# A change to a kernel

A Trainium2 kernel in raw Bass. Each change is traced through the code before it is run; then its result is given, and at the end why.

## The inputs

From the reference program:

~~~python
kernel_name = 'mk_dlrm_tower_d1_rec_r8_1a7abc'
~~~

The reference program's inputs, by name, type and shape:

~~~text
dense_ctx: float32 [512, 16]
ids: int32 [512, 39]
tbl_0: float32 [12500, 16]
tbl_1: float32 [12500, 16]
tbl_2: float32 [1250, 16]
tbl_3: float32 [1250, 16]
tbl_4: float32 [1000, 16]
tbl_5: float32 [1000, 16]
tbl_6: float32 [1250, 16]
tbl_7: float32 [125000, 16]
tbl_8: float32 [12500, 16]
tbl_9: float32 [1250, 16]
tbl_10: float32 [1250, 16]
tbl_11: float32 [1000, 16]
tbl_12: float32 [1250, 16]
tbl_13: float32 [1250, 16]
tbl_14: float32 [125000, 16]
tbl_15: float32 [1000, 16]
tbl_16: float32 [12500, 16]
tbl_17: float32 [1250, 16]
tbl_18: float32 [1250, 16]
tbl_19: float32 [125000, 16]
tbl_20: float32 [125000, 16]
tbl_21: float32 [1250, 16]
tbl_22: float32 [12500, 16]
tbl_23: float32 [12500, 16]
tbl_24: float32 [125000, 16]
tbl_25: float32 [12500, 16]
tbl_26: float32 [12500, 16]
tbl_27: float32 [12500, 16]
tbl_28: float32 [1250, 16]
tbl_29: float32 [125000, 16]
tbl_30: float32 [12500, 16]
tbl_31: float32 [125000, 16]
tbl_32: float32 [1000, 16]
tbl_33: float32 [1000, 16]
tbl_34: float32 [125000, 16]
tbl_35: float32 [1250, 16]
tbl_36: float32 [125000, 16]
tbl_37: float32 [125000, 16]
tbl_38: float32 [12500, 16]
W_top1: float32 [400, 512]
b_top1: float32 [512]
W_top2: float32 [512, 256]
b_top2: float32 [256]
W_top3: float32 [256, 1]
L0_rec_W0: float32 [128, 1521]
L0_rec_b0: float32 [128]
L0_rec_W1: float32 [128, 4992]
L0_rec_b1: float32 [128]
L0_rec_W2: float32 [128, 4992]
L0_rec_b2: float32 [128]
~~~

## The kernel

This version passes the check below.

~~~python
from contextlib import ExitStack
import numpy as np
import concourse.bass as bass
from concourse import mybir
F32 = mybir.dt.float32
F32R = mybir.dt.float32r
I32 = mybir.dt.int32
U32 = mybir.dt.uint32
ALU = mybir.AluOpType
ACT = mybir.ActivationFunctionType
AX = mybir.AxisListType
P = 128
B, F, D, H = 512, 39, 16, 128
FI, FO = 4, -(-F // 4)
FP = FI * FO
F1 = F + 1
CB = P // FI
COLS = CB * D
CHUNKS = B // CB
GB = P // D
GROUPS = CB // GB
R0 = F + 1
K0 = 3 * R0
T0 = (F // 2 + 1 + 2) // 3
COPIES = -(-(2 * R0 + F + 3 * T0) // F)
HID1, HID2, DENSE = 512, 256, 16
XT = 4
W1_PARTS = 3
C_FI, C_B, C_MASK = 0, FI, FI + CB
C_ID = C_MASK + GB
C_ALL = C_ID + P
JB = 4
OWNERS = "ADADAADADA"
BLOCKS = len(OWNERS)
HALF = BLOCKS // 2
NA, ND = OWNERS.count("A"), OWNERS.count("D")
NA0, ND0 = OWNERS[:HALF].count("A"), OWNERS[:HALF].count("D")
YA, YD = 4, 2
assert NA * GROUPS % YA == 0 and ND * GROUPS % YD == 0 and JB * BLOCKS >= F > JB * (BLOCKS - 1)
CHAINS = 2
STEPS = JB * ND
S_HALF = JB * NA0
S_CHAIN = F - STEPS
S_SUM = S_CHAIN + CHAINS
SLOTS = S_SUM + 1
L0_TILES, L0_PRODS = 4, 2
L0_AFTER = ((0, 3), (0, 8), (1, 3), (1, 8), (2, 3), (2, 8), (3, 1))
L0_AFTER_0 = ((1, 3), (1, 6), (1, 9), (2, 2), (2, 5), (2, 8), (3, 1))
LAY_AFTER, X0T_AFTER, G_AFTER = (0, 1), (1, 1), 6
DIAG_AFTER = {0: 0, 2: 1, 4: 2, 6: 3}
def lay_group(prev):
    return 0 if prev else 1
def fields_of(q):
    return range(JB * q, min(JB * q + JB, F))
def slot_of(q):
    return JB * OWNERS[:q].count("A")
def uses_before(i, ring, x):
    if i >= ring:
        return T0 * x + i - ring + 1
    return 0 if isinstance(x, int) and x == 0 else T0 * (x - 1) + range(i, T0, ring)[-1] + 1
def wait_done(engine, semaphore, count):
    if not (isinstance(count, int) and count <= 0):
        engine.wait_ge(semaphore, count)
def build(nc, a):
    ctx = ExitStack()
    with ctx:
        def sb(name, shape, dt=F32):
            return ctx.enter_context(nc.sbuf_tensor(name, shape, dt))
        def ps(name, shape=(P, 512), dt=F32):
            return ctx.enter_context(nc.psum_tensor(name, list(shape), dt))
        def sem(name):
            return ctx.enter_context(nc.semaphore(name))
        const = sb("const", [P, C_ALL])
        rows = sb("rows", [P, CHUNKS, FO], I32)
        first_row = sb("first_row", [P, FO], I32)
        emb = sb("emb", [P, 2, FO * D])
        wide = sb("wide", [P, D, FP])
        x0 = sb("x0", [FP, COLS])
        x0t = sb("x0t", [P, XT, GROUPS * F1])
        w0 = sb("w0", [K0, T0, H])
        w1h = sb("w1h", [P, F * H], F32R)
        w1l = sb("w1l", [P, F * H], F32R)
        w2 = sb("w2", [P, F, H])
        x0a = sb("x0a", [K0, COLS])
        tiles = sb("tiles", [K0, L0_TILES, COLS])
        prod0 = sb("prod0", [K0, L0_PRODS, COLS])
        x1 = sb("x1", [P, COLS])
        x1h = sb("x1h", [P, COLS], F32R)
        x1l = sb("x1l", [P, COLS], F32R)
        prods = sb("prods", [P, H, SLOTS])
        b1 = sb("b1", [P, H])
        chain = sb("chain", [P, CHAINS, H])
        x2t = sb("x2t", [P, GROUPS, H])
        diag = sb("diag", [P, 2, GB, F1])
        gram = sb("gram", [P, F1, B])
        z = sb("z", [P, 2, B])
        wt3 = sb("wt3", [P, HID2 // P])
        bias = sb("bias", [P, 2])
        bias2d = sb("bias2d", [P, 1])
        bt1 = sb("bt1", [P, HID1 // P])
        bt2 = sb("bt2", [P, HID2 // P])
        y = sb("y", [1, B])
        w0ab = gram[0:K0, 0:4, :].rearrange("p j b -> p (j b)")[:, 0:2 * T0 * H].rearrange("p (i n) -> p i n", i=2)
        after = prods[:, :, :].rearrange("p h s -> p (h s)")
        assert SLOTS * H >= 2 * HID1 + HID1 // P * HID2
        wt1 = after[:, 0:2 * HID1].rearrange("p (i n) -> p i n", i=2)
        wt2 = after[:, 2 * HID1:2 * HID1 + HID1 // P * HID2].rearrange("p (i n) -> p i n", i=HID1 // P)
        wt1_0, wt1d, dense = x1[:, :], x0a[0:DENSE, :], tiles[0:DENSE, 0, :]
        h1, h2 = gram[:, 0:4, :], gram[:, 4:6, :]
        scratch = nc.dram_tensor("x0_rows", (CHUNKS, COPIES * F, COLS), F32, kind="Internal").ap()
        acc0, misc = ps("acc0"), ps("misc")
        ya = [ps(f"ya{i}") for i in range(YA)]
        yd = [ps(f"yd{i}") for i in range(YD)]
        ids_in, const_in, w0_in, w1_in, w2_in = (sem(n) for n in ("ids_in", "const_in", "w0_in", "w1_in", "w2_in"))
        bias_in, mlp0_in, mlp_in, out_done = sem("bias_in"), sem("mlp0_in"), sem("mlp_in"), sem("out_done")
        gathered = [sem(f"gathered{i}") for i in range(2)]
        tile_in = [sem(f"tile_in{i}") for i in range(L0_TILES)]
        bias2d_ready = sem("bias2d_ready")
        w0_ready = sem("w0_ready")
        w1h_ready, w1_split = sem("w1h_ready"), sem("w1_split")
        rows_ready = sem("rows_ready")
        ones_ready = sem("ones_ready")
        wide_ready = sem("wide_ready")
        lay_done, x0_ready = sem("lay_done"), sem("x0_ready")
        scratch_in = sem("scratch_in")
        x0a_in = sem("x0a_in")
        prod0_ready, l0_done = sem("prod0_ready"), sem("l0_done")
        x1_ready = sem("x1_ready")
        x1h_front, x1h_back = sem("x1h_front"), sem("x1h_back")
        x1_front, x1_back = sem("x1_front"), sem("x1_back")
        z_sums = sem("z_sums")
        ya_ready, yd_ready = sem("ya_ready"), sem("yd_ready")
        ya_used, yd_used = sem("ya_used"), sem("yd_used")
        sums_done = sem("sums_done")
        x0t_done, x0t_ready = sem("x0t_done"), sem("x0t_ready")
        diag_ready = sem("diag_ready")
        g_done, g_ready = sem("g_done"), sem("g_ready")
        tail_mm, tail_act = sem("tail_mm"), sem("tail_act")
        FRONT, BACK = slice(0, (GROUPS - 1) * P), slice((GROUPS - 1) * P, COLS)
        def chunk_rows(c):
            return scratch[bass.ds(c, 1), :, :].rearrange("c r n -> (c r) n")
        def turned(c):
            return x0t[:, bass.ds(c & (XT - 1), 1), :].rearrange("p c n -> p (c n)")
        def w1_part(i):
            return slice(i * F // W1_PARTS * H, (i + 1) * F // W1_PARTS * H)
        def multiply0(engine, x, i):
            if i == 0:
                engine.wait_ge(x0a_in, 3 * 16 * (x + 1))
            slot = i % L0_TILES
            engine.wait_ge(tile_in[slot], 16 * (x * len(range(slot, T0, L0_TILES)) + i // L0_TILES + 1))
            wait_done(engine, l0_done, uses_before(i, L0_PRODS, x))
            engine.tensor_tensor(prod0[:, i % L0_PRODS, :], tiles[:, slot, :], x0a[:, :],
                                 ALU.mult).then_inc(prod0_ready, 1)
        hid, hid2 = (acc0, ya[0], ya[1], ya[2]), (yd[1], ya[3])
        block = ctx.enter_context(nc.Block())
        @block.sync
        def _(sp):
            def load_layer0(x):
                ready, free = 16 * (x + 1), T0 * x
                if not isinstance(x, int):
                    free = sp.to_reg(free)
                sp.wait_ge(scratch_in, ready)
                wait_done(sp, prod0_ready, free)
                for u in range(3):
                    sp.dma_start(x0a[u * R0:(u + 1) * R0, :], chunk_rows(x)[0:R0, :]).then_inc(x0a_in, 16)
                for i in range(T0):
                    wait_done(sp, prod0_ready, uses_before(i, L0_TILES, x))
                    sp.dma_start(tiles[:, i % L0_TILES, :],
                                 chunk_rows(x)[3 * i:3 * i + K0, :]).then_inc(tile_in[i % L0_TILES], 16)
            sp.dma_start(rows[:, :, :], a["ids"]).then_inc(ids_in, 16)
            sp.dma_start(first_row[:, :], a["first_row"]).then_inc(ids_in, 16)
            sp.dma_start(const[:, :], a["const"]).then_inc(const_in, 16)
            sp.dma_start(w0ab, a["w0ab"]).then_inc(w0_in, 16)
            for i, name in enumerate(("b0", "b2")):
                sp.dma_start(bias[:, i:i + 1], a[name].rearrange("(p o) -> p o", o=1)).then_inc(bias_in, 16)
            sp.dma_start(b1[:, :], a["b1"].rearrange("(o h) -> o h", o=1).to_broadcast([P, H])
                         ).then_inc(bias_in, 16)
            sp.dma_start(w2[:, :, :], a["w1"]).then_inc(w1_in, 16)
            load_layer0(0)
            load_layer0(1)
            sp.wait_ge(w1_split, W1_PARTS)
            sp.dma_start(w2[:, :, :], a["w2"]).then_inc(w2_in, 16)
            with sp.Fori(2, CHUNKS) as x:
                load_layer0(x)
            sp.dma_start(wt3[:, :], a["w_top3"]).then_inc(mlp_in, 16)
            sp.dma_start(bt1[:, :], a["b_top1"]).then_inc(mlp_in, 16)
            sp.dma_start(bt2[:, :], a["b_top2"]).then_inc(mlp_in, 16)
            sp.wait_ge(prod0_ready, T0 * CHUNKS)
            sp.dma_start(wt1d, a["W_top1"][3 * H:, :]).then_inc(mlp0_in, 16)
            sp.dma_start(dense, a["dense_t"]).then_inc(mlp0_in, 16)
            sp.wait_ge(x1_back, CHUNKS)
            sp.wait_ge(z_sums, CHUNKS)
            sp.dma_start(wt1_0, a["W_top1"][0:H, :]).then_inc(mlp0_in, 16)
            sp.wait_ge(sums_done, 2 * GROUPS * CHUNKS)
            sp.dma_start(wt1, a["W_top1"][H:3 * H, :].rearrange("(i p) n -> p i n", p=P)).then_inc(mlp_in, 16)
            sp.dma_start(wt2, a["W_top2"].rearrange("(i p) n -> p i n", p=P)).then_inc(mlp_in, 16)
            sp.wait_ge(tail_act, 8)
            sp.dma_start(a["out"].rearrange("b o -> o b"), y[:, :]).then_inc(out_done, 16)
            sp.wait_ge(out_done, 16)
        @block.gpsimd
        def _(pool):
            def gather(c, fo_range):
                wait_done(pool, wide_ready, c - 1)
                for fo in fo_range:
                    pool.indirect_dma_start(
                        emb[:, c % 2, fo * D:(fo + 1) * D], None, a["tables"],
                        bass.IndirectOffsetOnAxis(ap=rows[:, c, fo:fo + 1].bitcast(U32), axis=0),
                    ).then_inc(gathered[c % 2], 16)
            def widen(c):
                pool.wait_ge(gathered[c % 2], 16 * FO * (c // 2 + 1))
                if c:
                    pool.wait_ge(lay_done, c)
                e = emb[:, c % 2, :].rearrange("p (f d o) -> p d f o", d=D, o=1).to_broadcast([P, D, FO, FI])
                mask = const[:, C_FI:C_FI + FI].rearrange("p (d f o) -> p d f o", d=1, f=1)
                pool.tensor_tensor(wide[:, :, :].rearrange("p d (f o) -> p d f o", o=FI), e,
                                   mask.to_broadcast([P, D, FO, FI]), ALU.mult).then_inc(wide_ready, 1)
            def block_diagonal(c, g):
                n = GROUPS * c + g
                pool.wait_ge(x0t_ready, c + 1)
                wait_done(pool, g_done, n - 1)
                row = x0t[:, c % XT, g * F1:(g + 1) * F1].rearrange("p (o j) -> p o j", o=1)
                mask = const[:, C_MASK:C_MASK + GB].rearrange("p (b o) -> p b o", o=1)
                pool.tensor_tensor(diag[:, n % 2, :, :], row.to_broadcast([P, GB, F1]),
                                   mask.to_broadcast([P, GB, F1]), ALU.mult).then_inc(diag_ready, 1)
            pool.wait_ge(ids_in, 2 * 16)
            base = first_row[:, :].rearrange("p (o f) -> p o f", o=1).to_broadcast([P, CHUNKS, FO])
            pool.tensor_tensor(rows[:, :, :], rows[:, :, :], base, ALU.add).then_inc(rows_ready, 1)
            pool.wait_ge(rows_ready, 1)
            gather(0, range(FO))
            gather(1, range(1))
            pool.memset(x0t[:, :, :].rearrange("p c (g j) -> p (c g) j", j=F1)[:, :, F:F1], 1.0).then_inc(ones_ready, 1)
            pool.wait_ge(const_in, 16)
            pool.wait_ge(ones_ready, 1)
            widen(0)
            gather(1, range(1, FO))
            gather(2, range(2))
            widen(1)
            gather(2, range(2, FO))
            for c in range(CHUNKS):
                if c + 2 < CHUNKS:
                    widen(c + 2)
                for i in range(T0):
                    if c + 1 < CHUNKS:
                        multiply0(pool, c + 1, i)
                    if i in DIAG_AFTER:
                        block_diagonal(c, DIAG_AFTER[i])
                    if c + 3 < CHUNKS and 2 * i < FO:
                        gather(c + 3, range(2 * i, 2 * i + 2))
        @block.tensor
        def _(pe):
            def lay_out(c):
                pe.wait_ge(wide_ready, c + 1)
                for d in range(D):
                    mm = pe.matmul(misc[0:FP, d * CB:(d + 1) * CB], wide[:, d, :], const[:, C_B:C_B + CB],
                                   start=True, stop=True)
                mm.then_inc(lay_done, 1)
            def turn_x0(c):
                for g in range(GROUPS):
                    mm = pe.transpose(misc[:, g * F:(g + 1) * F], x0[0:F, g * P:(g + 1) * P],
                                      const[0:F, C_ID:C_ID + F])
                mm.then_inc(x0t_done, 1)
            def layer0(x, i):
                pe.wait_ge(prod0_ready, T0 * x + i + 1)
                if i == 0:
                    wait_done(pe, x1_ready, x)
                pe.matmul(acc0[:, :], w0[:, i, :], prod0[:, i % L0_PRODS, :],
                          start=(i == 0), stop=(i == T0 - 1)).then_inc(l0_done, 1)
            def gram_group(n, g):
                pe.wait_ge(sums_done, 2 * n + 2)
                pe.wait_ge(diag_ready, n + 1)
                wait_done(pe, g_ready, n)
                pe.matmul(misc[:, 0:GB * F1], x2t[:, g, :],
                          diag[:, g % 2, :, :].rearrange("p b j -> p (b j)"),
                          start=True, stop=True).then_inc(g_done, 1)
            def layer1_block(n, g, q):
                k = OWNERS[:q].count(OWNERS[q])
                if OWNERS[q] == "A":
                    out, ready = ya[(NA * g + k) % YA], ya_ready
                    wait_done(pe, ya_used, NA * n + k - YA + 1)
                else:
                    out, ready = yd[(ND * g + k) % YD], yd_ready
                    wait_done(pe, yd_used, JB * (ND * n + k - YD + 1))
                fields = fields_of(q)
                cols = slice(fields[0] * H, (fields[-1] + 1) * H)
                xs, out = slice(g * P, (g + 1) * P), out[:, 0:len(fields) * H]
                pe.matmul(out, x1h[:, xs], w1h[:, cols], start=True, stop=False)
                pe.matmul(out, x1h[:, xs], w1l[:, cols], start=False, stop=False)
                pe.matmul(out, x1l[:, xs], w1h[:, cols], start=False, stop=True).then_inc(ready, 1)
            def chunk(c, prev, nxt, lay):
                l0_after, late = L0_AFTER if prev else L0_AFTER_0, lay_group(prev)
                lay_after = LAY_AFTER[0] + late, LAY_AFTER[1]
                x0t_after = X0T_AFTER[0] + late, X0T_AFTER[1]
                for g in range(GROUPS):
                    if g == 0:
                        pe.wait_ge(x1_front, c + 1)
                    if g == GROUPS - 1:
                        pe.wait_ge(x1_back, c + 1)
                    for q in range(BLOCKS):
                        if lay and (g, q) == x0t_after:
                            pe.wait_ge(x0_ready, c + 3)
                            wait_done(pe, g_ready, GROUPS * c + late)
                        layer1_block(GROUPS * c + g, g, q)
                        if nxt and (g, q) in l0_after:
                            layer0(c + 1, l0_after.index((g, q)))
                        if lay and (g, q) == lay_after:
                            pe.wait_ge(x0t_ready, c + 2)
                            wait_done(pe, g_ready, GROUPS * c + late - 1)
                            lay_out(c + 2)
                        if lay and (g, q) == x0t_after:
                            turn_x0(c + 2)
                        if q == G_AFTER and (g or prev):
                            if lay and late <= g < late + 2:
                                pe.wait_ge((x0_ready, x0t_ready)[g - late], c + 3)
                            gram_group(GROUPS * c + g - 1, (g - 1) % GROUPS)
            pe.wait_ge(const_in, 16)
            lay_out(0)
            pe.wait_ge(x0_ready, 1)
            turn_x0(0)
            pe.wait_ge(w0_ready, 1)
            for i in range(T0):
                layer0(0, i)
            pe.wait_ge(x0t_ready, 1)
            lay_out(1)
            pe.wait_ge(x0_ready, 2)
            turn_x0(1)
            pe.wait_ge(w1_split, W1_PARTS)
            chunk(0, False, True, True)
            with pe.Fori(1, CHUNKS - 2) as c:
                chunk(c, True, True, True)
            chunk(CHUNKS - 2, True, True, False)
            chunk(CHUNKS - 1, True, False, False)
            def hidden1_early(m):
                cols = slice(m * P, (m + 1) * P)
                pe.matmul(hid[m][:, :], wt1_0[:, cols], z[:, 0, :], start=True, stop=False)
                pe.matmul(hid[m][:, :], wt1d[:, cols], dense, start=False, stop=False)
            pe.wait_ge(mlp0_in, 3 * 16)
            pe.wait_ge(z_sums, CHUNKS)
            hidden1_early(0)
            pe.wait_ge(ya_used, NA * GROUPS * CHUNKS - 2)
            hidden1_early(1)
            pe.wait_ge(ya_used, NA * GROUPS * CHUNKS)
            hidden1_early(2)
            hidden1_early(3)
            gram_group(GROUPS * CHUNKS - 1, GROUPS - 1)
            l2 = yd[0]
            pe.wait_ge(w2_in, 16)
            pe.wait_ge(g_ready, GROUPS * CHUNKS)
            for j in range(F):
                mm = pe.matmul(l2[:, :], w2[:, j, :], gram[:, j, :], start=(j == 0), stop=(j == F - 1))
            mm.then_inc(tail_mm, 1)
            pe.wait_ge(mlp_in, 5 * 16)
            for m, out in enumerate(hid):
                pe.matmul(out[:, :], wt1[:, 0, m * P:(m + 1) * P], gram[:, F, :], start=False, stop=False)
            pe.wait_ge(tail_act, 1)
            for m, out in enumerate(hid):
                pe.matmul(out[:, :], wt1[:, 1, m * P:(m + 1) * P], z[:, 1, :],
                          start=False, stop=True).then_inc(tail_mm, 1)
            for i in range(HID1 // P):
                pe.wait_ge(tail_act, 2 + i)
                for m, out in enumerate(hid2):
                    mm = pe.matmul(out[:, :], wt2[:, i, m * P:(m + 1) * P], h1[:, i, :],
                                   start=(i == 0), stop=(i == HID1 // P - 1))
                    if i == HID1 // P - 1:
                        mm.then_inc(tail_mm, 1)
            for i in range(HID2 // P):
                pe.wait_ge(tail_act, 6 + i)
                mm = pe.matmul(l2[0:1, :], wt3[:, i:i + 1], h2[:, i, :],
                               start=(i == 0), stop=(i == HID2 // P - 1))
            mm.then_inc(tail_mm, 1)
        @block.vector
        def _(dve):
            def multiply_add(c, g, q):
                n, k = GROUPS * c + g, OWNERS[:q].count("D")
                dve.wait_ge(yd_ready, ND * n + k + 1)
                for i, j in enumerate(fields_of(q)):
                    step = JB * k + i
                    wait_done(dve, yd_used, STEPS * n + step - CHAINS + 1)
                    product = yd[(ND * g + k) % YD][:, i * H:(i + 1) * H]
                    x = turned(c)[:, g * F1 + j:g * F1 + j + 1]
                    run = chain[:, step % CHAINS, :]
                    if step == STEPS - CHAINS:
                        wait_done(dve, sums_done, 2 * n)
                    out = run if step < STEPS - CHAINS else prods[:, :, S_CHAIN + step % CHAINS]
                    if step == 1:
                        dve.tensor_scalar(out, product, x, None, ALU.mult).then_inc(yd_used, 1)
                    else:
                        dve.scalar_tensor_tensor(out, product, x, run if step else b1[:, :],
                                                 ALU.mult, ALU.add).then_inc(yd_used, 1)
            def sum_half(c, g, half):
                n = GROUPS * c + g
                dve.wait_ge(ya_used, NA * n + (NA if half else NA0))
                if half:
                    dve.wait_ge(yd_used, STEPS * (n + 1))
                    dve.wait_ge(sums_done, 2 * n + 1)
                    wait_done(dve, g_done, n - GROUPS + 1)
                    src, out = prods[:, :, S_HALF:SLOTS], x2t[:, g, :]
                else:
                    wait_done(dve, sums_done, 2 * n)
                    src, out = prods[:, :, 0:S_HALF], prods[:, :, S_SUM]
                dve.tensor_reduce(out, src, AX.X, ALU.add).then_inc(sums_done, 1)
            def split_x1(c, cols, high, done):
                dve.wait_ge(high, c + 1)
                dve.tensor_tensor(x1l[:, cols], x1[:, cols], x1h[:, cols].bitcast(F32),
                                  ALU.subtract).then_inc(done, 1)
            def sum_dims(c):
                dve.tensor_reduce(z[:, 0, bass.ds(c * CB, CB)].rearrange("p (g b) -> p g b", g=GROUPS),
                                  x1[:, :].rearrange("p (g d b) -> p g b d", g=GROUPS, d=D), AX.X,
                                  ALU.add).then_inc(z_sums, 1)
            def chunk(c, prev, nxt):
                for g in range(GROUPS):
                    for half in range(2):
                        own = [q for q in range(half * HALF, (half + 1) * HALF) if OWNERS[q] == "D"]
                        for q in own:
                            multiply_add(c, g, q)
                            if q != own[0]:
                                continue
                            if nxt and (g, half) == (GROUPS - 1, 1):
                                split_x1(c + 1, FRONT, x1h_front, x1_front)
                            if (g, half) == (0, 0):
                                split_x1(c, BACK, x1h_back, x1_back)
                            if half:
                                sum_half(c, g, 0)
                            elif g:
                                sum_half(c, g - 1, 1)
                            elif prev:
                                sum_half(c - 1, GROUPS - 1, 1)
                            if (g, half) == (1, 0):
                                sum_dims(c)
            dve.wait_ge(w0_in, 16)
            dve.tensor_tensor(w0[:, :, :].rearrange("p s h -> p (s h)"), w0ab[:, 0], w0ab[:, 1],
                              ALU.add).then_inc(w0_ready, 1)
            w1 = w2[:, :, :].rearrange("p j h -> p (j h)")
            for i in range(W1_PARTS):
                dve.wait_ge(w1h_ready, i + 1)
                dve.tensor_tensor(w1l[:, w1_part(i)], w1[:, w1_part(i)], w1h[:, w1_part(i)].bitcast(F32),
                                  ALU.subtract).then_inc(w1_split, 1)
            for i in range(T0):
                multiply0(dve, 0, i)
            dve.wait_ge(bias_in, 3 * 16)
            split_x1(0, FRONT, x1h_front, x1_front)
            chunk(0, False, True)
            with dve.Fori(1, CHUNKS - 1) as c:
                chunk(c, True, True)
            chunk(CHUNKS - 1, True, False)
            sum_half(CHUNKS - 1, GROUPS - 1, 1)
        @block.scalar
        def _(act):
            def evacuate_layout(c):
                act.wait_ge(lay_done, c + 1)
                wait_done(act, x0t_done, c)
                wait_done(act, scratch_in, 16 * c)
                act.activation(x0[:, :].rearrange("p (g d b) -> p g d b", g=GROUPS, d=D),
                               misc[0:FP, :].rearrange("p (d g b) -> p g d b", d=D, b=GB),
                               ACT.Copy).then_inc(x0_ready, 1)
                act.wait_ge(x0_ready, c + 1)
                act.dma_start(chunk_rows(c).rearrange("(u j) n -> j u n", u=COPIES),
                              x0[0:F, :].rearrange("p (u n) -> p u n", u=1).to_broadcast([F, COPIES, COLS]),
                              ).then_inc(scratch_in, 16)
            def evacuate_x0t(c):
                act.wait_ge(x0t_done, c + 1)
                act.activation(turned(c).rearrange("p (g j) -> p g j", j=F1)[:, :, 0:F],
                               misc[:, 0:GROUPS * F].rearrange("p (g j) -> p g j", j=F),
                               ACT.Copy).then_inc(x0t_ready, 1)
            def evacuate_x1(c):
                act.wait_ge(l0_done, T0 * (c + 1))
                wait_done(act, z_sums, c)
                act.activation(x1[:, :], acc0[:, :], ACT.Identity, bias=bias[:, 0:1]).then_inc(x1_ready, 1)
                act.wait_ge(x1_ready, c + 1)
                act.activation(x1h[:, FRONT], x1[:, FRONT], ACT.Copy).then_inc(x1h_front, 1)
            def split_back(c):
                wait_done(act, ya_ready, NA * GROUPS * c)
                act.activation(x1h[:, BACK], x1[:, BACK], ACT.Copy).then_inc(x1h_back, 1)
            def evacuate_gram(n):
                act.wait_ge(g_done, n + 1)
                act.activation(gram[:, :, bass.ds(n * GB, GB)],
                               misc[:, 0:GB * F1].rearrange("p (b j) -> p j b", b=GB),
                               ACT.Copy).then_inc(g_ready, 1)
            def multiply(c, g, q):
                n, k = GROUPS * c + g, OWNERS[:q].count("A")
                act.wait_ge(ya_ready, NA * n + k + 1)
                if k in (0, NA0):
                    wait_done(act, sums_done, 2 * n + (1 if k else 0) - 1)
                for i, j in enumerate(fields_of(q)):
                    mm = act.activation(prods[:, :, slot_of(q) + i], ya[(NA * g + k) % YA][:, i * H:(i + 1) * H], ACT.Copy,
                                        scale=turned(c)[:, g * F1 + j:g * F1 + j + 1])
                mm.then_inc(ya_used, 1)
            def chunk(c, prev, nxt, lay):
                split_back(c)
                for g in range(GROUPS):
                    for q in range(BLOCKS):
                        if OWNERS[q] == "A":
                            multiply(c, g, q)
                        if lay and (g, q) == (LAY_AFTER[0] + lay_group(prev), LAY_AFTER[1] + 2):
                            evacuate_layout(c + 2)
                        if lay and (g, q) == (X0T_AFTER[0] + lay_group(prev), X0T_AFTER[1] + 2):
                            evacuate_x0t(c + 2)
                        if q == G_AFTER + 1 and (g or prev):
                            evacuate_gram(GROUPS * c + g - 1)
                        if nxt and (g, q) == (L0_AFTER[-1][0], L0_AFTER[-1][1] - 1):
                            evacuate_x1(c + 1)
            act.wait_ge(bias_in, 3 * 16)
            act.mul(bias2d[:, :], bias[:, 1:2], float(D)).then_inc(bias2d_ready, 1)
            evacuate_layout(0)
            evacuate_x0t(0)
            act.wait_ge(w1_in, 16)
            w1 = w2[:, :, :].rearrange("p j h -> p (j h)")
            for i in range(W1_PARTS):
                act.activation(w1h[:, w1_part(i)], w1[:, w1_part(i)], ACT.Copy).then_inc(w1h_ready, 1)
            evacuate_x1(0)
            evacuate_layout(1)
            evacuate_x0t(1)
            chunk(0, False, True, True)
            with act.Fori(1, CHUNKS - 2) as c:
                chunk(c, True, True, True)
            chunk(CHUNKS - 2, True, True, False)
            chunk(CHUNKS - 1, True, False, False)
            evacuate_gram(GROUPS * CHUNKS - 1)
            act.wait_ge(tail_mm, 1)
            act.wait_ge(bias2d_ready, 1)
            act.activation(z[:, 1, :], yd[0][:, :], ACT.Identity, bias=bias2d[:, 0:1]).then_inc(tail_act, 1)
            act.wait_ge(mlp_in, 5 * 16)
            for m, src in enumerate(hid):
                act.wait_ge(tail_mm, 2 + m)
                act.activation(h1[:, m, :], src[:, :], ACT.Relu, bias=bt1[:, m:m + 1]).then_inc(tail_act, 1)
            for m, src in enumerate(hid2):
                act.wait_ge(tail_mm, 6 + m)
                act.activation(h2[:, m, :], src[:, :], ACT.Relu, bias=bt2[:, m:m + 1]).then_inc(tail_act, 1)
            act.wait_ge(tail_mm, 8)
            act.activation(y[:, :], yd[0][0:1, :], ACT.Copy).then_inc(tail_act, 1)
def constants():
    pack = np.zeros((P, C_ALL), np.float32)
    for row in range(P):
        pack[row, C_FI + row // CB] = 1.0
        pack[row, C_B + row % CB] = 1.0
        pack[row, C_MASK + row % GB] = 1.0
        pack[row, C_ID + row] = 1.0
    return pack
def layer0_layout(w):
    w = w.reshape(H, F, F)
    pair = np.zeros((K0, 2, T0, H), np.float32)
    i = np.arange(F)
    for tile in range(T0):
        for u in range(3):
            shift = 3 * tile + u
            if shift > F // 2:
                continue
            pair[R0 * u:R0 * u + F, 0, tile] = w[:, i, (i + shift) % F].T
            if shift:
                pair[R0 * u:R0 * u + F, 1, tile] = w[:, (i + shift) % F, i].T
    return pair.reshape(K0, 2, T0 * H)
def kernel(**inputs):
    import concourse.bacc as bacc
    from concourse.bass_utils import run_bass_kernel_spmd
    def host(name):
        return np.ascontiguousarray(np.asarray(inputs[name]))
    tables = [host(f"tbl_{f}") for f in range(F)]
    starts = np.cumsum([0] + [len(t) for t in tables])
    field = np.minimum(np.arange(FP), F - 1).reshape(FO, FI)
    arrays = {
        "tables": np.concatenate(tables),
        "ids": host("ids").reshape(CHUNKS, CB, F)[:, :, field].transpose(3, 1, 0, 2).reshape(P, CHUNKS, FO),
        "first_row": np.repeat(starts[field.T].astype(np.int32), CB, axis=0),
        "const": constants(),
        "w0ab": layer0_layout(host("L0_rec_W0")),
        "w1": host("L0_rec_W1").reshape(H, F, H).transpose(2, 1, 0),
        "w2": host("L0_rec_W2").reshape(H, F, H).transpose(2, 1, 0),
        "b0": host("L0_rec_b0"), "b1": host("L0_rec_b1"), "b2": host("L0_rec_b2"),
        "W_top1": host("W_top1"), "W_top2": host("W_top2"),
        "dense_t": host("dense_ctx").T,
        "w_top3": host("W_top3").reshape(HID2 // P, P).T,
        "b_top1": host("b_top1").reshape(HID1 // P, P).T,
        "b_top2": host("b_top2").reshape(HID2 // P, P).T,
    }
    nc = bacc.Bacc("TRN2", target_bir_lowering=False, num_devices=1)
    aps = {}
    for name in arrays:
        arrays[name] = np.ascontiguousarray(arrays[name])
        aps[name] = nc.dram_tensor(f"in_{name}", arrays[name].shape, mybir.dt.from_np(arrays[name].dtype),
                                   kind="ExternalInput").ap()
    aps["out"] = nc.dram_tensor("out_y", (B, 1), F32, kind="ExternalOutput").ap()
    build(nc, aps)
    r = run_bass_kernel_spmd(nc, [{f"in_{n}": v for n, v in arrays.items()}], core_ids=[0])
    return r.results[0]["out_y"]
~~~

## The check

Each version is built for the chip and then run in the instruction-level simulator with its race detector on. The run must end, and the outputs must be finite and agree with the reference within bounds. A version can fail by a data race, a semaphore race, a deadlock, NaN or inf, wrong values, a read of memory that it has not written, or a refusal by the build. The simulator fills memory that was never written with NaN and refuses most reads of bytes that still belong to an earlier tile. The race detector takes semaphore waits and drains, with what follows from them, as order. Queue order serves between TensorE's matmuls and transposes, except in the row-tile case below; on another engine it does not order a compute instruction's write after an earlier compute instruction's read, whatever the distance. It also counts as data races, when nothing orders them, two engines on one PSUM bank and 32-partition quadrant, reads included; two matmuls from different row tiles of one tiling mode into one bank and quadrant; and two Pool instructions in which different Q7 cores both read or both write the same 16 partitions, the cores being counted from each operand's start partition. A wait on an engine's compute instruction covers its earlier compute instructions. Most reads of SBUF or PSUM bytes last written under another tensor's name are refused, padding included.

## Change 1, to the kernel above

~~~diff
--- before.py
+++ after.py
@@ -1,4 +1,5 @@
 from contextlib import ExitStack
+from itertools import islice
 import numpy as np
 import concourse.bass as bass
 from concourse import mybir
@@ -25,6 +26,12 @@
 COPIES = -(-(2 * R0 + F + 3 * T0) // F)
 HID1, HID2, DENSE = 512, 256, 16
 XT = 4
+OLD = 4
+SET = P // CB
+SETS = CHUNKS // SET - 1
+STEPS_X0 = 4
+DS = D // STEPS_X0
+assert OLD == SET
 W1_PARTS = 3
 C_FI, C_B, C_MASK = 0, FI, FI + CB
 C_ID = C_MASK + GB
@@ -46,10 +53,37 @@
 L0_TILES, L0_PRODS = 4, 2
 L0_AFTER = ((0, 3), (0, 8), (1, 3), (1, 8), (2, 3), (2, 8), (3, 1))
 L0_AFTER_0 = ((1, 3), (1, 6), (1, 9), (2, 2), (2, 5), (2, 8), (3, 1))
-LAY_AFTER, X0T_AFTER, G_AFTER = (0, 1), (1, 1), 6
+G_AFTER = 6
+LATE_L0 = (0, SET - 1)
+X0_AT = {(0, 1, 1): 2, (1, 0, 1): 3, (2, 2, 8): 4, (2, 3, 1): 5, (2, 3, 8): 6, (3, 0, 1): 7}
+TURN_AT = {(0, 2, 1): 2, (1, 1, 1): 3, (3, 1, 1): 4, (3, 3, 1): 5}
+ROWS_AT = {(3, 0, 4): 4, (3, 2, 6): 5}
+for c_ in range(SET, CHUNKS - 2):
+    TURN_AT[c_, 3, 1] = c_ + 2
+    ROWS_AT[c_, 2, 6] = c_ + 2
+for m_ in range(2, SETS + 1):
+    for s_, (g_, q_) in enumerate(((0, 1), (0, 8), (1, 1), (1, 8))):
+        X0_AT[SET * m_ - 2, g_, q_] = OLD + STEPS_X0 * (m_ - 1) + s_
+EVACUATED = 2
+SET_AT = {(0, 5): (1, 4), (0, 6): (1, 4)}
+for i_ in range(T0):
+    SET_AT[1, i_] = 1, 3 - i_ % 2
+    SET_AT[2, i_] = 1, 3
+    if i_:
+        SET_AT[3, i_] = 2, 2
+    SET_AT[4, i_] = SET_AT[5, i_] = 2, 2
+    if i_ > 3:
+        SET_AT[6, i_] = 3, 2
+    SET_AT[7, i_] = SET_AT[8, i_] = SET_AT[9, i_] = 3, 2
 DIAG_AFTER = {0: 0, 2: 1, 4: 2, 6: 3}
-def lay_group(prev):
-    return 0 if prev else 1
+def done_by(table, first, at):
+    return first + sum(key < at for key in table)
+def behind(table, at):
+    c, g, q = at
+    q -= EVACUATED
+    if q < 0:
+        c, g, q = (c, g - 1, q + BLOCKS) if g else (c - 1, GROUPS - 1, q + BLOCKS)
+    return table.get((c, g, q))
 def fields_of(q):
     return range(JB * q, min(JB * q + JB, F))
 def slot_of(q):
@@ -71,11 +105,12 @@
         def sem(name):
             return ctx.enter_context(nc.semaphore(name))
         const = sb("const", [P, C_ALL])
-        rows = sb("rows", [P, CHUNKS, FO], I32)
-        first_row = sb("first_row", [P, FO], I32)
+        rows = sb("rows", [P, OLD * FO + SETS * F], I32)
+        first_row = sb("first_row", [P, OLD * FO + SETS * F], I32)
         emb = sb("emb", [P, 2, FO * D])
+        embs = sb("embs", [P, F * D])
         wide = sb("wide", [P, D, FP])
-        x0 = sb("x0", [FP, COLS])
+        x0 = sb("x0", [FP, SET, COLS])
         x0t = sb("x0t", [P, XT, GROUPS * F1])
         w0 = sb("w0", [K0, T0, H])
         w1h = sb("w1h", [P, F * H], F32R)
@@ -113,6 +148,7 @@
         yd = [ps(f"yd{i}") for i in range(YD)]
         ids_in, const_in, w0_in, w1_in, w2_in = (sem(n) for n in ("ids_in", "const_in", "w0_in", "w1_in", "w2_in"))
         bias_in, mlp0_in, mlp_in, out_done = sem("bias_in"), sem("mlp0_in"), sem("mlp_in"), sem("out_done")
+        set_in = sem("set_in")
         gathered = [sem(f"gathered{i}") for i in range(2)]
         tile_in = [sem(f"tile_in{i}") for i in range(L0_TILES)]
         bias2d_ready = sem("bias2d_ready")
@@ -139,6 +175,8 @@
         FRONT, BACK = slice(0, (GROUPS - 1) * P), slice((GROUPS - 1) * P, COLS)
         def chunk_rows(c):
             return scratch[bass.ds(c, 1), :, :].rearrange("c r n -> (c r) n")
+        def x0_of(c):
+            return x0[:, c % SET, :]
         def turned(c):
             return x0t[:, bass.ds(c & (XT - 1), 1), :].rearrange("p c n -> p (c n)")
         def w1_part(i):
@@ -167,7 +205,7 @@
                     wait_done(sp, prod0_ready, uses_before(i, L0_TILES, x))
                     sp.dma_start(tiles[:, i % L0_TILES, :],
                                  chunk_rows(x)[3 * i:3 * i + K0, :]).then_inc(tile_in[i % L0_TILES], 16)
-            sp.dma_start(rows[:, :, :], a["ids"]).then_inc(ids_in, 16)
+            sp.dma_start(rows[:, :], a["ids"]).then_inc(ids_in, 16)
             sp.dma_start(first_row[:, :], a["first_row"]).then_inc(ids_in, 16)
             sp.dma_start(const[:, :], a["const"]).then_inc(const_in, 16)
             sp.dma_start(w0ab, a["w0ab"]).then_inc(w0_in, 16)
@@ -202,10 +240,20 @@
             def gather(c, fo_range):
                 wait_done(pool, wide_ready, c - 1)
                 for fo in fo_range:
+                    i = c * FO + fo
                     pool.indirect_dma_start(
                         emb[:, c % 2, fo * D:(fo + 1) * D], None, a["tables"],
-                        bass.IndirectOffsetOnAxis(ap=rows[:, c, fo:fo + 1].bitcast(U32), axis=0),
+                        bass.IndirectOffsetOnAxis(ap=rows[:, i:i + 1].bitcast(U32), axis=0),
                     ).then_inc(gathered[c % 2], 16)
+            def gather_set(m, f_range):
+                if m > 1:
+                    pool.wait_ge(lay_done, OLD + STEPS_X0 * (m - 1))
+                for f in f_range:
+                    i = OLD * FO + (m - 1) * F + f
+                    pool.indirect_dma_start(
+                        embs[:, f * D:(f + 1) * D], None, a["tables"],
+                        bass.IndirectOffsetOnAxis(ap=rows[:, i:i + 1].bitcast(U32), axis=0),
+                    ).then_inc(set_in, 16)
             def widen(c):
                 pool.wait_ge(gathered[c % 2], 16 * FO * (c // 2 + 1))
                 if c:
@@ -223,8 +271,7 @@
                 pool.tensor_tensor(diag[:, n % 2, :, :], row.to_broadcast([P, GB, F1]),
                                    mask.to_broadcast([P, GB, F1]), ALU.mult).then_inc(diag_ready, 1)
             pool.wait_ge(ids_in, 2 * 16)
-            base = first_row[:, :].rearrange("p (o f) -> p o f", o=1).to_broadcast([P, CHUNKS, FO])
-            pool.tensor_tensor(rows[:, :, :], rows[:, :, :], base, ALU.add).then_inc(rows_ready, 1)
+            pool.tensor_tensor(rows[:, :], rows[:, :], first_row[:, :], ALU.add).then_inc(rows_ready, 1)
             pool.wait_ge(rows_ready, 1)
             gather(0, range(FO))
             gather(1, range(1))
@@ -236,16 +283,20 @@
             gather(2, range(2))
             widen(1)
             gather(2, range(2, FO))
+            left = {m: iter(range(F)) for m in range(1, SETS + 1)}
             for c in range(CHUNKS):
-                if c + 2 < CHUNKS:
+                if c + 2 < OLD:
                     widen(c + 2)
                 for i in range(T0):
                     if c + 1 < CHUNKS:
                         multiply0(pool, c + 1, i)
                     if i in DIAG_AFTER:
                         block_diagonal(c, DIAG_AFTER[i])
-                    if c + 3 < CHUNKS and 2 * i < FO:
-                        gather(c + 3, range(2 * i, 2 * i + 2))
+                    if c == 0 and 2 * i < FO:
+                        gather(3, range(2 * i, 2 * i + 2))
+                    elif (c, i) in SET_AT:
+                        m, n = SET_AT[c, i]
+                        gather_set(m, islice(left[m], n))
         @block.tensor
         def _(pe):
             def lay_out(c):
@@ -254,11 +305,21 @@
                     mm = pe.matmul(misc[0:FP, d * CB:(d + 1) * CB], wide[:, d, :], const[:, C_B:C_B + CB],
                                    start=True, stop=True)
                 mm.then_inc(lay_done, 1)
+            def turn_set(m, s):
+                pe.wait_ge(set_in, 16 * F * m)
+                by_dim = embs[:, :].rearrange("p (f d) -> p d f", d=D)
+                for i in range(DS):
+                    mm = pe.transpose(misc[0:F, i * P:(i + 1) * P], by_dim[:, DS * s + i, :], const[:, C_ID:C_ID + P])
+                mm.then_inc(lay_done, 1)
             def turn_x0(c):
                 for g in range(GROUPS):
-                    mm = pe.transpose(misc[:, g * F:(g + 1) * F], x0[0:F, g * P:(g + 1) * P],
+                    mm = pe.transpose(misc[:, g * F:(g + 1) * F], x0_of(c)[0:F, g * P:(g + 1) * P],
                                       const[0:F, C_ID:C_ID + F])
                 mm.then_inc(x0t_done, 1)
+            def misc_free(at):
+                pe.wait_ge(x0_ready, done_by(X0_AT, 2, at))
+                pe.wait_ge(x0t_ready, done_by(TURN_AT, 2, at))
+                wait_done(pe, g_ready, GROUPS * at[0] + at[1] - (1 if at[2] <= G_AFTER else 0))
             def layer0(x, i):
                 pe.wait_ge(prod0_ready, T0 * x + i + 1)
                 if i == 0:
@@ -268,7 +329,6 @@
             def gram_group(n, g):
                 pe.wait_ge(sums_done, 2 * n + 2)
                 pe.wait_ge(diag_ready, n + 1)
-                wait_done(pe, g_ready, n)
                 pe.matmul(misc[:, 0:GB * F1], x2t[:, g, :],
                           diag[:, g % 2, :, :].rearrange("p b j -> p (b j)"),
                           start=True, stop=True).then_inc(g_done, 1)
@@ -286,31 +346,29 @@
                 pe.matmul(out, x1h[:, xs], w1h[:, cols], start=True, stop=False)
                 pe.matmul(out, x1h[:, xs], w1l[:, cols], start=False, stop=False)
                 pe.matmul(out, x1l[:, xs], w1h[:, cols], start=False, stop=True).then_inc(ready, 1)
-            def chunk(c, prev, nxt, lay):
-                l0_after, late = L0_AFTER if prev else L0_AFTER_0, lay_group(prev)
-                lay_after = LAY_AFTER[0] + late, LAY_AFTER[1]
-                x0t_after = X0T_AFTER[0] + late, X0T_AFTER[1]
+            def chunk(c):
+                l0_after = L0_AFTER_0 if c in LATE_L0 else L0_AFTER
                 for g in range(GROUPS):
                     if g == 0:
                         pe.wait_ge(x1_front, c + 1)
                     if g == GROUPS - 1:
                         pe.wait_ge(x1_back, c + 1)
                     for q in range(BLOCKS):
-                        if lay and (g, q) == x0t_after:
-                            pe.wait_ge(x0_ready, c + 3)
-                            wait_done(pe, g_ready, GROUPS * c + late)
+                        at = c, g, q
                         layer1_block(GROUPS * c + g, g, q)
-                        if nxt and (g, q) in l0_after:
+                        if c + 1 < CHUNKS and (g, q) in l0_after:
                             layer0(c + 1, l0_after.index((g, q)))
-                        if lay and (g, q) == lay_after:
-                            pe.wait_ge(x0t_ready, c + 2)
-                            wait_done(pe, g_ready, GROUPS * c + late - 1)
-                            lay_out(c + 2)
-                        if lay and (g, q) == x0t_after:
-                            turn_x0(c + 2)
-                        if q == G_AFTER and (g or prev):
-                            if lay and late <= g < late + 2:
-                                pe.wait_ge((x0_ready, x0t_ready)[g - late], c + 3)
+                        if at in X0_AT:
+                            misc_free(at)
+                            if X0_AT[at] < OLD:
+                                lay_out(X0_AT[at])
+                            else:
+                                turn_set((X0_AT[at] - OLD) // STEPS_X0 + 1, (X0_AT[at] - OLD) % STEPS_X0)
+                        if at in TURN_AT:
+                            misc_free(at)
+                            turn_x0(TURN_AT[at])
+                        if q == G_AFTER and (g or c):
+                            misc_free(at)
                             gram_group(GROUPS * c + g - 1, (g - 1) % GROUPS)
             pe.wait_ge(const_in, 16)
             lay_out(0)
@@ -324,11 +382,8 @@
             pe.wait_ge(x0_ready, 2)
             turn_x0(1)
             pe.wait_ge(w1_split, W1_PARTS)
-            chunk(0, False, True, True)
-            with pe.Fori(1, CHUNKS - 2) as c:
-                chunk(c, True, True, True)
-            chunk(CHUNKS - 2, True, True, False)
-            chunk(CHUNKS - 1, True, False, False)
+            for c in range(CHUNKS):
+                chunk(c)
             def hidden1_early(m):
                 cols = slice(m * P, (m + 1) * P)
                 pe.matmul(hid[m][:, :], wt1_0[:, cols], z[:, 0, :], start=True, stop=False)
@@ -341,6 +396,7 @@
             pe.wait_ge(ya_used, NA * GROUPS * CHUNKS)
             hidden1_early(2)
             hidden1_early(3)
+            pe.wait_ge(g_ready, GROUPS * CHUNKS - 1)
             gram_group(GROUPS * CHUNKS - 1, GROUPS - 1)
             l2 = yd[0]
             pe.wait_ge(w2_in, 16)
@@ -445,17 +501,24 @@
             sum_half(CHUNKS - 1, GROUPS - 1, 1)
         @block.scalar
         def _(act):
+            def write_rows(c):
+                act.wait_ge(x0_ready, c + 1 if c < OLD else OLD + STEPS_X0 * (c // SET))
+                act.dma_start(chunk_rows(c).rearrange("(u j) n -> j u n", u=COPIES),
+                              x0_of(c)[0:F, :].rearrange("p (u n) -> p u n", u=1).to_broadcast([F, COPIES, COLS]),
+                              ).then_inc(scratch_in, 16)
             def evacuate_layout(c):
                 act.wait_ge(lay_done, c + 1)
-                wait_done(act, x0t_done, c)
-                wait_done(act, scratch_in, 16 * c)
-                act.activation(x0[:, :].rearrange("p (g d b) -> p g d b", g=GROUPS, d=D),
+                act.activation(x0_of(c).rearrange("p (g d b) -> p g d b", g=GROUPS, d=D),
                                misc[0:FP, :].rearrange("p (d g b) -> p g d b", d=D, b=GB),
                                ACT.Copy).then_inc(x0_ready, 1)
-                act.wait_ge(x0_ready, c + 1)
-                act.dma_start(chunk_rows(c).rearrange("(u j) n -> j u n", u=COPIES),
-                              x0[0:F, :].rearrange("p (u n) -> p u n", u=1).to_broadcast([F, COPIES, COLS]),
-                              ).then_inc(scratch_in, 16)
+                write_rows(c)
+            def evacuate_set(m, s):
+                act.wait_ge(lay_done, OLD + STEPS_X0 * (m - 1) + s + 1)
+                act.wait_ge(x0t_done, SET * m)
+                act.wait_ge(scratch_in, 16 * SET * m)
+                act.activation(x0[0:F, :, :].rearrange("p c (g d b) -> p d (c g) b", g=GROUPS, d=D)[:, DS * s:DS * (s + 1)],
+                               misc[0:F, :].rearrange("p (d n b) -> p d n b", d=DS, b=GB),
+                               ACT.Copy).then_inc(x0_ready, 1)
             def evacuate_x0t(c):
                 act.wait_ge(x0t_done, c + 1)
                 act.activation(turned(c).rearrange("p (g j) -> p g j", j=F1)[:, :, 0:F],
@@ -484,19 +547,25 @@
                     mm = act.activation(prods[:, :, slot_of(q) + i], ya[(NA * g + k) % YA][:, i * H:(i + 1) * H], ACT.Copy,
                                         scale=turned(c)[:, g * F1 + j:g * F1 + j + 1])
                 mm.then_inc(ya_used, 1)
-            def chunk(c, prev, nxt, lay):
+            def chunk(c):
                 split_back(c)
                 for g in range(GROUPS):
                     for q in range(BLOCKS):
+                        at = c, g, q
                         if OWNERS[q] == "A":
                             multiply(c, g, q)
-                        if lay and (g, q) == (LAY_AFTER[0] + lay_group(prev), LAY_AFTER[1] + 2):
-                            evacuate_layout(c + 2)
-                        if lay and (g, q) == (X0T_AFTER[0] + lay_group(prev), X0T_AFTER[1] + 2):
-                            evacuate_x0t(c + 2)
-                        if q == G_AFTER + 1 and (g or prev):
+                        step, turn = behind(X0_AT, at), behind(TURN_AT, at)
+                        if step is not None and step < OLD:
+                            evacuate_layout(step)
+                        elif step is not None:
+                            evacuate_set((step - OLD) // STEPS_X0 + 1, (step - OLD) % STEPS_X0)
+                        if turn is not None:
+                            evacuate_x0t(turn)
+                        if at in ROWS_AT:
+                            write_rows(ROWS_AT[at])
+                        if q == G_AFTER + 1 and (g or c):
                             evacuate_gram(GROUPS * c + g - 1)
-                        if nxt and (g, q) == (L0_AFTER[-1][0], L0_AFTER[-1][1] - 1):
+                        if c + 1 < CHUNKS and (g, q) == (L0_AFTER[-1][0], L0_AFTER[-1][1] - 1):
                             evacuate_x1(c + 1)
             act.wait_ge(bias_in, 3 * 16)
             act.mul(bias2d[:, :], bias[:, 1:2], float(D)).then_inc(bias2d_ready, 1)
@@ -509,11 +578,8 @@
             evacuate_x1(0)
             evacuate_layout(1)
             evacuate_x0t(1)
-            chunk(0, False, True, True)
-            with act.Fori(1, CHUNKS - 2) as c:
-                chunk(c, True, True, True)
-            chunk(CHUNKS - 2, True, True, False)
-            chunk(CHUNKS - 1, True, False, False)
+            for c in range(CHUNKS):
+                chunk(c)
             evacuate_gram(GROUPS * CHUNKS - 1)
             act.wait_ge(tail_mm, 1)
             act.wait_ge(bias2d_ready, 1)
@@ -556,10 +622,15 @@
     tables = [host(f"tbl_{f}") for f in range(F)]
     starts = np.cumsum([0] + [len(t) for t in tables])
     field = np.minimum(np.arange(FP), F - 1).reshape(FO, FI)
+    ids, first = host("ids"), starts[:F].astype(np.int32)
+    old = ids[:OLD * CB].reshape(OLD, CB, F)[:, :, field].transpose(3, 1, 0, 2).reshape(P, OLD * FO)
+    sets = ids[OLD * CB:].reshape(SETS, P, F).transpose(1, 0, 2).reshape(P, SETS * F)
+    first_old = np.tile(np.repeat(first[field.T], CB, axis=0), (1, OLD))
+    first_sets = np.tile(first, (P, SETS))
     arrays = {
         "tables": np.concatenate(tables),
-        "ids": host("ids").reshape(CHUNKS, CB, F)[:, :, field].transpose(3, 1, 0, 2).reshape(P, CHUNKS, FO),
-        "first_row": np.repeat(starts[field.T].astype(np.int32), CB, axis=0),
+        "ids": np.concatenate([old, sets], axis=1),
+        "first_row": np.concatenate([first_old, first_sets], axis=1),
         "const": constants(),
         "w0ab": layer0_layout(host("L0_rec_W0")),
         "w1": host("L0_rec_W1").reshape(H, F, H).transpose(2, 1, 0),
~~~

### Trace

1. Hunks in order.
 - Constants: `OLD = SET = 4`, `SETS = 3`, `STEPS_X0 = DS = 4`, and the tables X0_AT, TURN_AT, ROWS_AT, SET_AT; `done_by` and `behind` replace `lay_group`.
 - SBUF: `rows` and `first_row` become [128, 157]; `embs` [128, 624] is new; `x0` grows to [40, 4, 512].
 - Semaphore `set_in` is new; `x0_of(c)` picks slot c % 4.
 - Pool: `gather` indexes flat, `gather_set` is added, `widen` runs only for chunks below 4.
 - PE: `turn_set`, `misc_free`, and a static chunk loop replacing Fori.
 - ACT: `write_rows` is split out, `evacuate_set` is added, and two waits leave `evacuate_layout`.
 - Host: ids and first_row are re-laid.

2. Space. Per partition in bytes: const 688, rows and first_row 628 each, emb 1280, embs 2496, wide 2560, x0 8192, x0t 2560, w0 3584, w1h + w1l + w2 59904, x0a 2048, tiles 8192, prod0 4096, x1 with its halves 6144, prods 13312, b1 512, chain 1024, x2t 2048, diag 2560, gram 81920, z 4096, small ones 44, y 2048. The total is 210564. The Trainium skill's SBUF page gives about 208 KiB usable, so about 2,200 remain; rounding a few small tensors does not use that up.

3. Do the new layouts agree? Set m has partition p = 32·(local chunk) + b, from `ids[OLD * CB:].reshape(SETS, P, F)`. The transpose has in [128, 39] with step 16, identity [128, 128] and out [39, 128]; four fill the 512 columns of misc. Columns are (d, n, b) with n = 4·chunk + group. The destination `p d (c g) b` merges c (step 512) with g (step 128, count 4), which is one stride. Shapes are [39, 4, 16, 8] on both sides. Index columns end at 40 + 117 − 1 = 156. Values match.

4. Are all 39 columns of embs written before a turn? Set 1: 8 at c=0, 18 at c=1, 13 at c=2 ending at i=4. Set 2: 12 + 14 + 13, ending at c=5, i=6. Set 3: 6 + 14 + 14 + 5, ending at c=9, i=2. `islice` stops at 39. PE holds on `set_in, 16 * F * m`, that is 624, 1248, 1872, each a full total. Set 2's first gather waits lay_done 8, which is after set 1's turns, so neither overwriting nor mixed counting on set_in occurs.

5. misc sharing. At (3,0,1): x0_ready 2+5 = 7, x0t_ready 2+2 = 4, g_ready 12−1 = 11. Issued by then are x0 steps 0 to 6, turns 0 to 3, grams 0 to 10. All earlier ACT reads of the bank are covered. At (6,3,1), x0_ready 12 covers set 2 before `turn_x0(8)`. The count for q above 6 adds the gram just issued.

6. Deadlock? ACT answers a PE event at q+2. PE (2,3,1) needs ACT's step 4 at (2,3,0), which precedes `evacuate_x1(3)` there; that one needs layer0 at (2,3,1), issued before `misc_free`. Pool at c=6, i=4 waits lay_done 12, from PE (6,1,8); PE gets there with products up to multiply0(7,3) and diag 25, both already issued. PE (2,2,8) needs Pool c=2, i=4, which needs layer0(3,2) at (2,1,3) and gram 8 at (2,1,6). No cycle appears.

7. x0 reuse. `evacuate_set(2, s)` waits x0t_done 8 (turn 7 at (5,3,1)) and scratch_in 128 (rows 7 issued at (5,2,6)). Both are full totals issued earlier. For m=1 the totals are 4 and 64. That guards the overwrite of x0.

8. What went with the removed waits? The old lines were `wait_done(act, x0t_done, c)` and `wait_done(act, scratch_in, 16 * c)`. The second kept only one row write in flight on scratch_in. The consumer remains in `load_layer0`: `sp.wait_ge(scratch_in, ready)` with ready = 16·(x+1). Can a later row write now supply part of that count?
 - x=0: row write 1 is issued in `evacuate_layout(1)`, after `evacuate_x1(0)` waits l0_done 7. That needs prod0 of chunk 0, which needs x0a_in, which needs SP past scratch_in 16. Ordered.
 - x=1: SP waits 32. Row write 2 is issued at ACT (0,1,3), after lay_done 3 from PE (0,1,1).

9. Does anything before ACT (0,1,3) imply that row write 1 landed? PE `lay_out(2)` needs wide_ready 3, x0_ready 2, x0t_ready 2 and g_ready 0. Pool's `widen(2)` is the first act of c=0, ahead of `multiply0(pool, 1, 0)`. In chunk 0 layer0(1, 0) comes only at PE (0,1,3) (`L0_AFTER_0`), after the (0,1,1) layout. The first gram is at (0,1,6). DVE in those groups uses yd, chain and sums of chunk 0 only, and its `multiply0` calls are chunk 0's. ACT's own waits there are ya_ready, sums_done and lay_done. None passes through SP's wait for 32.

10. So with scratch_in at 16, row writes 1 and 2 may both be in flight on ACT's queue, and a count of 32 can be made of increments from either. The Trainium skill's DMA page says that completion is not FIFO per issuing engine and that two DMAs in flight sharing one semaphore let such a wait pass before the earlier one lands; it asks for one semaphore per in-flight slot. SP would then read `chunk_rows(1)` while it is still being written.

11. Repeats elsewhere? Row write 3 comes at ACT (1,0,3), while layer0(2, 0) is at PE (1,0,3), so writes 2 and 3 can overlap likewise against SP's wait for 48. From chunk 4 on they are a chunk apart, (4,2,6) then (5,2,6), and layer0 work of the earlier one lies between.

12. Remaining places: x0t slot 0 is rewritten for chunk 4 at ACT (3,1,3), after chunk 0's readers. The tail's `g_ready` wait of 63 replaces the one removed from `gram_group`. `rows` operands are plain 2-D int32 adds of equal shape.

13. Weighing: layout, counts, bank and space close. The unguarded shared scratch_in counter is a structural fault, independent of timing if the detector reasons on possible orders. The consequent DRAM race rests on the same missing order, but the semaphore wait is met first. The forecast is a semaphore race on scratch_in; the residual doubt is whether same-queue DMA increments are treated as ordered by the checker.

Verdict before the run: it fails with a semaphore race (chance of passing: 17 in 100).

### Result

The version failed with a semaphore race.

~~~text
SemaphoreRace: Activation (I-6105) increments semaphore 125:scratch_in from 32 to 48 and is not ordered after SP (I-75)'s wait for it >= 32, which can be met by Activation (I-6058) (incremented it to 32) and also by this update: on hardware the wait may pass after either.
~~~

## Trying a fix

Steps 8 to 10 found this fault. SP (I-75)'s wait for 32 is for chunk 1; Activation (I-6058) is row write 1, and Activation (I-6105) is row write 2, raising scratch_in to 48. `write_rows` needs the dropped wait for 16·c, which also mends step 11's pair.

~~~diff
--- before.py
+++ after.py
@@ -503,4 +503,5 @@
         def _(act):
             def write_rows(c):
+                wait_done(act, scratch_in, 16 * c)
                 act.wait_ge(x0_ready, c + 1 if c < OLD else OLD + STEPS_X0 * (c // SET))
                 act.dma_start(chunk_rows(c).rearrange("(u j) n -> j u n", u=COPIES),
~~~

Each row write is issued only after all earlier ones reached their full count, so its increments come after those that SP's wait counts. The ACT wait is met by DMAs already issued, so no cycle is added; for chunk 4 `evacuate_set` has already waited for 64. The four x0 slots and the set layout stay. What remains is a fault hidden behind this one, in the misc sharing or the new gathers; their counts close on recounting. Chance of passing: 88 in 100.

The patched version passed the check.

The run confirms the cause: one wait in `write_rows` clears the message; the patched version was not run on a chip. It cures the fault. It gives up the overlap of row writes 1 and 2, and of 2 and 3. From row write 4 on it adds nothing, since `evacuate_set` or layer0 work already orders them, so the wait could also stand in `evacuate_layout`, which serves chunks 0 to 3.

## Why change 1 failed

The deciding rule comes from the message, and the Trainium skill's DMA page agrees: with two DMAs in flight on one semaphore, a wait can pass before the earlier one has landed. An increment that the wait does not count is safe once it is ordered after the wait, or after the increments that the wait counts.

The passing kernel had the second order: `wait_done(act, scratch_in, 16 * c)` in `evacuate_layout` held each row write until all earlier ones were in. Without it a chip could load stale `chunk_rows(1)` into `x0a` and `tiles` (not run).

The trace in hindsight. Steps 8 to 10 decided it. The message settles the doubt left in step 13: the checker does not take the increments of these two DMAs as ordered by their shared queue.

Step 6 is false in "ACT answers a PE event at q+2": layouts and turns come at q+2, but grams at q+1, by `if q == G_AFTER + 1`. Its conclusion stands.

Step 9's list of ACT's own waits leaves out x0_ready in `write_rows`. ACT raises that count itself, so the wait brings no order with SP.

The second overlap in step 11, row writes 2 and 3 against SP's wait for 48, has the same cause. The message does not name it, and the wait in the patched version covers it too. Step 11's "From chunk 4 on they are a chunk apart" holds for the row writes issued in loop chunk 4 and later. It leaves out row writes 4 and 5, both issued in loop chunk 3, at (3,0,4) and (3,2,6); `layer0(4, 0)` at (3,1,3) orders them.

To carry over. When a change splits or moves a DMA that raises a shared counting semaphore, check that each removed wait on that semaphore by the issuing engine comes back. Otherwise, show that the next transfer's increments come after the consumer's wait for the earlier one, or after the increments which that wait counts. A semaphore for each transfer in flight also removes the fault.
